# A change to a kernel

A Trainium2 kernel in raw Bass. Each change is traced through the code before it is run; then its result is given, and at the end why.

## The inputs

From the reference program:

~~~python
kernel_name = 'mk_adj_preln_d1_adj_1024_ce7db2'
_drawn_inputs = setup_inputs
def setup_inputs(seed: int = 0):
    np.random.seed(seed)
    _w = jnp.asarray
    def _rec_inputs():
        import jax
        import jax.numpy as jnp
        _gk = jax.random.key(seed)
        x = -0.0003929 + 0.9999 * jax.random.normal(jax.random.fold_in(_gk, 1), (32, 512, 1024), jnp.float32)
        _w = (1.0 + jnp.arange(512, dtype=jnp.float32)) ** -0.5
        _w = _w / _w.mean()
        _pij = jnp.clip(0.0078125 * _w[:, None] * _w[None, :], 0.0, 1.0)
        _a = jax.random.uniform(jax.random.fold_in(_gk, 2), (512, 512)) < _pij
        _a = jnp.logical_or(_a, jnp.swapaxes(_a, -1, -2))
        _a = jnp.logical_or(_a, jnp.eye(512, dtype=bool))
        _af = _a.astype(jnp.float32)
        _af = _af * jax.random.uniform(jax.random.fold_in(_gk, 3), (512, 512), jnp.float32, 0.05, 0.198159)
        adj = _af
        return x, adj
    x, adj = _rec_inputs()
    def _L0_gnn_setup():
        import jax, jax.numpy as jnp
        import numpy as np
        NEG_SLOPE = 0.01
        key = jax.random.key(seed)
        k1, k2, k3, k4, k5 = jax.random.split(key, 5)
        B, C, N, O = (32, 512, 1024, 512)
        x = jax.random.normal(k1, (B, C, N), dtype=jnp.float32)
        wq = jax.random.normal(k2, (C,), dtype=jnp.float32) * (1.0 / np.sqrt(C))
        wk = jax.random.normal(k3, (C,), dtype=jnp.float32) * (1.0 / np.sqrt(C))
        wm = jax.random.normal(k4, (O, C), dtype=jnp.float32) * (1.0 / np.sqrt(C))
        bm = jax.random.normal(k5, (O,), dtype=jnp.float32) * 0.01
        return {'x': x, 'wq': wq, 'wk': wk, 'wm': wm, 'bm': bm}
    _L0_gnn_all = _L0_gnn_setup()
    _L0_gnn_in = {k: v for k, v in _L0_gnn_all.items() if k in ('wq', 'wk', 'bm', )}
    del _L0_gnn_all
    return {
        "x": x,
        "adj": adj,
        "L0_gnn_wq": _L0_gnn_in["wq"],
        "L0_gnn_wk": _L0_gnn_in["wk"],
        "L0_gnn_bm": _L0_gnn_in["bm"],
    }
def setup_inputs(seed=0):
    import zlib
    import numpy as np
    out = dict(_drawn_inputs(seed))
    spreads = {}
    factors = {'L0_gnn_wq': 8.0, 'L0_gnn_wk': 8.0, 'L0_gnn_bm': 6.631}
    for name, (base, spread) in spreads.items():
        noise = np.random.default_rng([zlib.crc32(name.encode()), seed]).standard_normal(out[name].shape)
        drawn = base * np.exp(spread * noise) if base else spread * noise
        out[name] = jnp.asarray(drawn.astype(out[name].dtype))
    for name, factor in factors.items():
        out[name] = (out[name] * factor).astype(out[name].dtype)
    return out
~~~

## The kernel

This version passes the check below. Parts that the changes do not touch are left out, as marked.

~~~python
from contextlib import ExitStack
import concourse.bass as bass
from concourse import mybir
F32 = mybir.dt.float32
F16 = mybir.dt.float16
I32 = mybir.dt.int32
ALU = mybir.AluOpType
ACT = mybir.ActivationFunctionType
AX = mybir.AxisListType
P = 128
H_SCALE = 2.0 ** 10
P_SCALE = 2.0 ** 15
# ... lines 13 to 17 left out
RATIO_CAP = 80.0
def gnn_layer(nc, x, adj, wq, wk, bm, out):
    B, C, N = x.shape
    O = adj.shape[0]
    CT, NT, OT = C // P, N // P, O // P
    HALF = N // 2
# ... lines 24 to 32 stand in the diff
    with ExitStack() as ctx:
        def sb(name, shape, dt=F32):
            return ctx.enter_context(nc.sbuf_tensor(name, shape, dt))
        def bank(name):
            return ctx.enter_context(nc.psum_tensor(name, [P, 512], F32))
        def sem(name):
            return ctx.enter_context(nc.semaphore(name))
        xs = sb("xs", [P, CT, N])
        h_hi = sb("h_hi", [P, 2, CT, N], F16)
        h_lo = sb("h_lo", [P, 2, CT, N], F16)
        h32 = sb("h32", [P, 2, N])
        v_hi = sb("v_hi", [P, 2, NT, O], F16)
        v_lo = sb("v_lo", [P, 2, NT, O], F16)
        p_hi = sb("p_hi", [P, 2, NT, HALF], F16)
        p_lo = sb("p_lo", [P, 2, NT, HALF], F16)
        ab_row = sb("ab_row", [P, 2, N])
        den_row = sb("den_row", [P, 2, N])
# ... lines 50 to 61 stand in the diff
        unscale_q = sb("unscale_q", [P, 2])
        wqk_row = den_out[:, :].rearrange("p (i c) -> p i c", i=2)
        x_second = res[:, :, :].rearrange("p (c h) n -> p c (h n)", h=2)
        scrap_wm = den_row[:, :, :].rearrange("p r (h c) -> p (r h) c", h=2)
        scrap_wqk = y
        wqk_col = sb("wqk_col", [P, 2, CT])
        rows = sb("rows", [P, OT + 2])
        pow2 = sb("pow2", [P, OT + 2])
        inv2 = sb("inv2", [P, OT + 2])
        stats = sb("stats", [P, CT, 2, 6])
        moments = sb("moments", [P, CT, 2])
        var_eps = sb("var_eps", [P, CT])
        rstd = sb("rstd", [P, CT])
        half_y2 = sb("half_y2", [P, CT])
# ... lines 76 to 81 stand in the diff
        logs = sb("logs", [P, 3, NT])
        cols = sb("cols", [P, 2, 3, NT])
        den_part = sb("den_part", [P, 2, NT])
        den = sb("den", [P, NT])
        ab_pad = sb("ab_pad", [P, P])
        ab_col = ab_pad[:, 0:2 * NT].rearrange("p (r t) -> p r t", r=2)
# ... lines 88 to 102 stand in the diff
        s_w = sem("wm_loaded")
        s_x = [sem(f"x_loaded_{c}") for c in range(CT)]
        s_x1 = [sem(f"x1_loaded_{c}") for c in range(CT)]
        s_xr = [sem(f"x_residual_loaded_{k}") for k in range(U)]
        s_id = sem("identity_ready")
        s_abs = sem("abs_sums")
# ... lines 109 to 115 stand in the diff
        s_wh = sem("wmT_hi_ready")
        s_wl = sem("wmT_lo_ready")
        s_ln = sem("ln_chain")
        s_hhi = sem("h_hi_ready")
# ... lines 120 to 126 stand in the diff
        s_dw = sem("den_rows_written")
        s_dr = sem("den_rows_loaded")
        s_dn = sem("denominator_chain")
        s_aw = sem("ab_rows_written")
        s_ar = [sem(f"ab_rows_loaded_{i}") for i in range(2)]
        s_az = sem("ab_pad_zeroed")
        s_aT = sem("ab_transposed")
        s_at = sem("ab_rows_copied")
# ... lines 135 to 139 left out
        s_vhi = sem("v_hi_ready")
        s_vlo = [sem(f"v_split_{i}") for i in range(2)]
        s_acc = sem("unit_accumulated")
        s_y = [sem(f"relu_done_{i}") for i in range(2)]
        s_add = sem("unit_finished")
        s_st = [sem(f"stored_{k}") for k in range(U)]
        def nxt(b, by=1):
            j = b[1] + by
            return (b[0] + j // 2, j % 2)
        def at(b, batch):
            return isinstance(b[0], int) and b == batch
        def cnt(b, per, n):
            return b[0] * (2 * per) + (b[1] * per + n)
        def wait(eng, semaphore, value):
            if not (isinstance(value, int) and value <= 0):
                eng.wait_ge(semaphore, value)
        first, second = (0, 0), (0, 1)
        LN_OPS = 3 + 3 * NEWTON + 2 + 1
        Q_OPS = 7
        DEN_PARTS = 2
        DEN_LEN = N // DEN_PARTS
        D_OPS = NT * DEN_PARTS + 3
        block = ctx.enter_context(nc.Block())
        @block.sync
        def _(sp):
            def channels(b, c):
                return x[b[0] * 2 + b[1], c * P:(c + 1) * P, :]
            def load_x(b, c):
                wait(sp, s_h32, cnt(b, CT, c + 1 - CT))
                sp.dma_start(xs[:, c, :], channels(b, c)).then_inc(s_x[c], 16)
            def tile_of(tensor, b, k):
                hf, ot = divmod(k, OT)
                return tensor[b[0] * 2 + b[1], ot * P:(ot + 1) * P, hf * HALF:(hf + 1) * HALF]
            def load_residual(b, k):
                wait(sp, s_st[k], cnt(b, 16, 0))
                sp.dma_start(res[:, k, :], tile_of(x, b, k)).then_inc(s_xr[k], 16)
            def store(b, k):
                sp.wait_ge(s_add, cnt(b, U, k + 1))
                sp.dma_start(tile_of(out, b, k), res[:, k, :]).then_inc(s_st[k], 16)
            def write_den_rows(b):
                sp.wait_ge(s_exp, cnt(b, 2, 1))
                with nc.allow_non_contiguous_dma(reason="8 floats per partition and row"):
                    sp.dma_start(den_dram.rearrange("r p t -> p r t"), cols[:, b[1], 0:2, :]).then_inc(s_dw, 16)
            def load_den_rows(b):
                sp.wait_ge(s_dw, cnt(b, 16, 16))
                sp.dma_start(den_row[:, :, :].rearrange("p r n -> p (r n)"),
                             den_dram.rearrange("r p t -> (r p t)").partition_broadcast(P)).then_inc(s_dr, 16)
            def write_ab_rows(b):
                sp.wait_ge(s_at, cnt(b, 1, 1))
                sp.dma_start(ab_dram.rearrange("r t p -> (r t) p"), ab_t[:, :]).then_inc(s_aw, 16)
            def load_ab_rows(b):
                sp.wait_ge(s_aw, cnt(b, 16, 16))
                for hf in range(2):
                    nodes = slice(hf * HALF, (hf + 1) * HALF)
                    sp.dma_start(ab_row[:, :, nodes],
                                 ab_dram.rearrange("r t p -> r (t p)")[:, nodes].partition_broadcast(P)).then_inc(s_ar[hf], 16)
# ... lines 196 to 198 left out
            for c in range(CT):
                sp.dma_start(x_second[:, c, :], channels(second, c)).then_inc(s_x1[c], 16)
            write_den_rows(first)
            load_den_rows(first)
            for c in range(CT):
                sp.dma_start(xs[:, c, :], channels((1, 0), c)).then_inc(s_x[c], 16)
            for k in range(U):
                sp.wait_ge(s_h32, CT + k // 2 + 1)
# ... lines 207 to 215 stand in the diff
                        write_ab_rows(nxt(b))
                        load_ab_rows(nxt(b))
                    store(b, k)
                    if one:
                        load_residual(nxt(b), k - 1)
                    if three and k == 4:
                        for c in range(CT):
# ... lines 223 to 231 stand in the diff
                period((i, 0), True, True, True)
                period((i, 1), True, True, True)
            period((PAIRS - 1, 0), True, True, True)
            period((PAIRS - 1, 1), True, True, False)
            period((PAIRS, 0), True, False, False)
            period((PAIRS, 1), False, False, False)
            for k in range(U):
                sp.wait_ge(s_st[k], 16 * B)
        @block.tensor
        def _(pe):
            def transposed_weights():
                pe.wait_ge(s_id, 2)
                for ot in range(OT):
                    pe.wait_ge(s_wm[ot // 2], ot % 2 + 1)
                    for ct in range(CT):
                        mm = pe.transpose(wmT_ps[ct][:, ot * P:(ot + 1) * P],
# ... lines 248 to 272 stand in the diff
                pe.transpose(qmax_ps, qmax_p[:, 0:1].to_broadcast([P, P]), ident[:, :]).then_inc(s_qmT, 1)
# ... lines 274 to 310 stand in the diff
                        pe.wait_ge(s_plo, cnt(b, G, NT * hf + nt + 1))
                    pe.matmul(ps[:, :], v_hi[:, b[1], nt, chans], p_hi[:, hf, nt, :], start=(nt == 0), stop=False)
                    pe.matmul(ps[:, :], v_hi[:, b[1], nt, chans], p_lo[:, hf, nt, :], start=False, stop=False)
                    mm = pe.matmul(ps[:, :], v_lo[:, b[1], nt, chans], p_hi[:, hf, nt, :],
# ... lines 315 to 326 stand in the diff
                    unit(b, k, one)
# ... lines 328 to 348 stand in the diff
            period((0, 1), True, True)
            with pe.Fori(1, PAIRS) as i:
                period((i, 0), True, True)
                period((i, 1), True, True)
            period((PAIRS, 0), True, False)
            period((PAIRS, 1), False, False)
        @block.scalar
        def _(act):
            def load_weights():
                for i, w in enumerate((wq, wk)):
                    act.dma_start(wqk_row[:, i, :], w.partition_broadcast(P)).then_inc(s_wr, 16)
                act.dma_start(wm_nat[:, :, :], adj.rearrange("(t p) c -> p t c", p=P)).then_inc(s_w, 16)
                with nc.allow_non_contiguous_dma(reason="512 weights and biases, once"):
                    for i, w in enumerate((wq, wk)):
                        act.dma_start(wqk_col[:, i, :], w.rearrange("(t p) -> p t", p=P)).then_inc(s_wv, 16)
                    act.dma_start(bias_o[:, :], bm.rearrange("(t p) -> p t", p=P)).then_inc(s_wv, 16)
            def absolute_sums():
                act.wait_ge(s_wr, 16 * 2)
                for i in range(2):
                    act.activation(scrap_wqk[:, i, :], wqk_row[:, i, :], ACT.Abs,
                                   accum_out=rows[:, OT + i:OT + i + 1]).then_inc(s_abs, 1)
                act.wait_ge(s_w, 16)
                for ot in range(OT):
                    act.activation(scrap_wm[:, ot, :], wm_nat[:, ot, :], ACT.Abs,
                                   accum_out=rows[:, ot:ot + 1]).then_inc(s_abs, 1)
# ... lines 374 to 380 stand in the diff
                    wait(act, s_v, cnt(b, NT, -NT))
                src = x_second if at(b, second) else xs
                act.activation(h_hi[:, b[1], ct, :], src[:, ct, :], ACT.Relu, bias=ln_shift[:, b[1], ct:ct + 1],
                               scale=ln_scale[:, b[1], ct:ct + 1]).then_inc(s_hhi, 1)
            def h_full(b, ct):
                wait(act, s_hlo, cnt(b, CT, ct - 1))
                src = x_second if at(b, second) else xs
                act.activation(h32[:, ct % 2, :], src[:, ct, :], ACT.Relu, bias=ln_shift[:, b[1], ct:ct + 1],
                               scale=ln_scale[:, b[1], ct:ct + 1]).then_inc(s_h32, 1)
# ... lines 390 to 392 left out
            def exponentials(b):
                act.wait_ge(s_qc, cnt(b, Q_OPS, Q_OPS))
                act.activation(cols[:, b[1], 0:2, :], logs[:, 0:2, :], ACT.Exp).then_inc(s_exp, 1)
                act.activation(cols[:, b[1], 2, :], logs[:, 2, :], ACT.Exp, scale=1.0 - LEAK).then_inc(s_exp, 1)
            def leak(b, t):
# ... lines 398 to 402 left out
                wait(act, s_plo, cnt(b, G, t - RING + 1 if t >= RING else 0))
                act.activation(ring[t % RING][:, :], ab_row[:, 1, hf * HALF:(hf + 1) * HALF], ACT.Copy,
                               scale=cols[:, b[1], 1, nt:nt + 1]).then_inc(s_lk, 1)
            def p_upper(b, t):
                hf, nt = divmod(t, NT)
                act.wait_ge(s_p, cnt(b, G, t + 1))
                if nt == 0:
                    wait(act, s_acc, cnt(b, U, OT * (hf + 1) - U))
# ... lines 411 to 417 stand in the diff
                if k == 0 and at(b, first):
                    act.wait_ge(s_un, 2)
                act.wait_ge(s_acc, cnt(b, U, k + 1))
                wait(act, s_add, cnt(b, U, k - 1))
                act.activation(y[:, k % 2, :], mix[k % MIX][:, :], ACT.Relu, bias=bias_o[:, ot:ot + 1],
                               scale=unscale_o[:, ot:ot + 1]).then_inc(s_y[k % 2], 1)
            def period(b, one, two):
                h = nxt(b, 2)
                leak(b, NT)
                leak(b, NT + 1)
                for nt in range(NT):
# ... lines 429 to 441 stand in the diff
                    h_full(h, 2)
                    h_full(h, 3)
                relu(b, 4)
                if one:
                    n = nxt(b)
                    leak(n, 0)
                    leak(n, 1)
                    for nt in range(NT):
                        p_upper(n, nt)
                        if nt < NT - 2:
# ... lines 452 to 468 stand in the diff
                h_upper(first, ct)
            h_full_first(2)
            h_full_first(3)
            weights_upper()
            exponentials(first)
            for nt in range(3):
                v_upper(first, nt)
            for ct in range(CT):
                h_upper(second, ct)
                h_full(second, ct)
                v_upper(first, 3 + ct)
            v_upper(first, 7)
# ... lines 481 to 487 stand in the diff
            for nt in range(NT):
                p_upper(first, nt)
                if nt < NT - 2:
                    leak(first, nt + 2)
                if nt % 2 == 0:
                    v_upper(second, 4 + nt // 2)
# ... lines 494 to 501 left out
        def _(dve):
            def weight_scales():
                dve.wait_ge(s_abs, OT + 2)
                dve.tensor_scalar(rows[:, :], rows[:, :], 1e-25, 1e30, ALU.max, ALU.min).then_inc(s_su, 1)
                dve.wait_ge(s_su, 1)
                dve.tensor_scalar(pow2[:, :].bitcast(I32), rows[:, :].bitcast(I32), 0x7F800000, None,
                                  ALU.bitwise_and).then_inc(s_su, 1)
                dve.wait_ge(s_su, 2)
                dve.reciprocal(inv2[:, :], pow2[:, :]).then_inc(s_su, 1)
# ... lines 511 to 518 stand in the diff
                    dve.wait_ge(s_x1[ct], 16)
                else:
                    src = xs
                    dve.wait_ge(s_x[ct], 16 if at(b, first) else cnt(b, 16, 0))
                for s in range(2):
                    ins = dve.bn_stats(stats[:, ct, s, :], src[:, ct, s * HALF:(s + 1) * HALF])
                if ct == CT - 1:
                    ins.then_inc(s_ln, 1)
            def normaliser(b):
                n = [1]
                def link(ins):
                    ins.then_inc(s_ln, 1)
# ... lines 531 to 534 left out
                for ct in range(CT):
                    ins = dve.bn_aggr(moments[:, ct, :], stats[:, ct, :, :].rearrange("p s j -> p (s j)"))
                link(ins)
                link(dve.tensor_scalar(var_eps[:, :], moments[:, :, 1], EPS, None, ALU.add))
                link(dve.tensor_scalar(rstd[:, :].bitcast(I32), var_eps[:, :].bitcast(I32), -0.5, float(0x5F3759DF),
                                       ALU.mult, ALU.add))
                for _ in range(NEWTON):
                    link(dve.scalar_tensor_tensor(out=half_y2[:, :], in0=rstd[:, :], scalar=-0.5, in1=rstd[:, :],
                                                  op0=ALU.mult, op1=ALU.mult))
                    link(dve.tensor_tensor(t_y[:, :], half_y2[:, :], var_eps[:, :], ALU.mult))
                    link(dve.scalar_tensor_tensor(out=rstd[:, :], in0=t_y[:, :], scalar=1.5, in1=rstd[:, :],
                                                  op0=ALU.add, op1=ALU.mult))
                link(dve.tensor_scalar(ln_scale[:, b[1], :], rstd[:, :], H_SCALE, None, ALU.mult))
                dve.scalar_tensor_tensor(out=ln_shift[:, b[1], :], in0=moments[:, :, 0], scalar=-H_SCALE,
                                         in1=rstd[:, :], op0=ALU.mult, op1=ALU.mult).then_inc(s_ln, 1)
                assert n[0] + 1 == LN_OPS
            def h_full_first(ct):
                dve.wait_ge(s_ln, LN_OPS)
                dve.tensor_scalar(h32[:, ct, :], xs[:, ct, :], ln_scale[:, 0, ct:ct + 1],
                                  ln_shift[:, 0, ct:ct + 1], ALU.mult, ALU.add).then_inc(s_h32, 2)
            def h_lower_first(ct):
                dve.wait_ge(s_hhi, ct + 1)
                if ct < 2:
                    src = h32[:, ct, :]
                    dve.wait_ge(s_h32, 2 * (ct + 1))
# ... lines 560 to 562 left out
                dve.scalar_tensor_tensor(out=h_lo[:, 0, ct, :], in0=src, scalar=0.0,
                                         in1=h_hi[:, 0, ct, :], op0=ALU.max, op1=ALU.subtract).then_inc(s_hlo, 1)
            def copy_ab(b):
                dve.wait_ge(s_aT, cnt(b, 1, 1))
                dve.tensor_copy(ab_t[:, :], ab_ps[0:2 * NT, :]).then_inc(s_at, 1)
            def h_lower(b, ct):
                dve.wait_ge(s_hhi, cnt(b, CT, ct + 1))
                dve.wait_ge(s_h32, cnt(b, CT, ct + 1))
                dve.tensor_tensor(h_lo[:, b[1], ct, :], h32[:, ct % 2, :], h_hi[:, b[1], ct, :],
                                  ALU.subtract).then_inc(s_hlo, 1)
# ... lines 573 to 587 stand in the diff
                q_link(b, 4, dve.tensor_reduce(qmax[:, :], qmax_ps, AX.X, ALU.max))
                dve.tensor_scalar(logs[:, 0, :], qk[:, 0, :], qmax[:, 0:1], None, ALU.subtract).then_inc(s_qc, 1)
                dve.tensor_scalar(logs[:, 1, :], qk[:, 0, :], qmax[:, 0:1], LEAK, ALU.subtract,
                                  ALU.mult).then_inc(s_qc, 1)
                dve.tensor_scalar(logs[:, 2, :], qk[:, 1, :], qmax[:, 0:1], RATIO_CAP, ALU.add,
                                  ALU.min).then_inc(s_qc, 1)
            def denominator(b, nt):
# ... lines 595 to 597 left out
                for part in range(DEN_PARTS):
                    done = nt * DEN_PARTS + part
                    nodes = slice(part * DEN_LEN, (part + 1) * DEN_LEN)
                    if done >= DEN_PARTS:
                        dve.wait_ge(s_dn, cnt(b, D_OPS, done + 1 - DEN_PARTS))
                    dve.scalar_tensor_tensor(out=den_out[:, nodes], in0=den_row[:, 0, nodes],
                                             scalar=cols[:, b[1], 2, nt:nt + 1], in1=den_row[:, 1, nodes],
                                             op0=ALU.mult, op1=ALU.max,
                                             accum_out=den_part[:, part, nt:nt + 1]).then_inc(s_dn, 1)
            def row_scales(b):
                dve.wait_ge(s_dn, cnt(b, D_OPS, NT * DEN_PARTS))
                dve.tensor_tensor(den[:, :], den_part[:, 0, :], den_part[:, 1, :], ALU.add).then_inc(s_dn, 1)
# ... lines 610 to 612 left out
                dve.tensor_tensor(ab_col[:, 0, :], cols[:, b[1], 2, :], ab_col[:, 1, :], ALU.mult).then_inc(s_dn, 1)
            def weight(b, t):
# ... lines 615 to 620 left out
                dve.scalar_tensor_tensor(out=ring[t % RING][:, :], in0=ab_row[:, 0, hf * HALF:(hf + 1) * HALF],
                                         scalar=cols[:, b[1], 0, nt:nt + 1], in1=ring[t % RING][:, :],
                                         op0=ALU.mult, op1=ALU.max).then_inc(s_p, 1)
            def p_lower(b, t):
                hf, nt = divmod(t, NT)
                dve.wait_ge(s_phi, cnt(b, G, t + 1))
                dve.scalar_tensor_tensor(out=p_lo[:, hf, nt, :], in0=ring[t % RING][:, :], scalar=P_SCALE,
# ... lines 628 to 636 stand in the diff
                    if nt < NT - 1:
                        weight(b, nt + 1)
# ... lines 639 to 652 stand in the diff
                    h_lower(h, 1)
                if one:
                    copy_ab(nxt(b))
                if two:
                    h_lower(h, 2)
                    h_lower(h, 3)
            def late(b, one, two, three):
                h = nxt(b, 2)
# ... lines 661 to 676 stand in the diff
            normaliser(first)
            weight_scales()
            for ot in range(2):
                dve.tensor_scalar(wm_nat[:, ot, :], wm_nat[:, ot, :], inv2[:, ot:ot + 1], V_BITS,
                                  ALU.mult, ALU.mult).then_inc(s_wm[0], 1)
            h_full_first(0)
# ... lines 683 to 726 stand in the diff
            for nt in range(NT):
                if nt < NT - 1:
                    weight(first, nt + 1)
                p_lower(first, nt)
                if nt % 2 == 0:
                    v_lower(second, 4 + nt // 2)
# ... lines 733 to 745 left out
            early((PAIRS, 0), True, False)
            late((PAIRS, 0), True, False, False)
            early((PAIRS, 1), False, False)
        @block.gpsimd
        def _(pool):
            pool.memset(ident[:, :], 1.0).then_inc(s_id, 1)
# ... lines 752 to 758 stand in the diff
                pool.tensor_scalar(wm_nat[:, ot, :], wm_nat[:, ot, :], inv2[:, ot:ot + 1], V_BITS,
                                   ALU.mult, ALU.mult).then_inc(s_wm[1], 1)
            pool.wait_ge(s_wv, 16 * 3)
# ... lines 762 to 789 stand in the diff
                pool.tensor_tensor(res[:, k, :], res[:, k, :], y[:, k % 2, :], ALU.add).then_inc(s_add, 1)
            def period(b):
                for k in range(U):
                    finish(b, k)
            period((0, 0))
# ... lines 795 to 817 left out
~~~

## The check

Each version is built for the chip and then run in the instruction-level simulator with its race detector on. The run must end, and the outputs must be finite and agree with the reference within bounds. A version can fail by a data race, a semaphore race, a deadlock, NaN or inf, wrong values, a read of memory that it has not written, or a refusal by the build. The simulator fills memory that was never written with NaN and refuses most reads of bytes that still belong to an earlier tile.

## Change 1, to the kernel above

~~~diff
--- before.py
+++ after.py
@@ -24,9 +24,8 @@
     U = 2 * OT
     G = 2 * NT
     RING = 3
-    QG = 32
-    NQ = P // QG
-    QN = N // NQ
+    OH = O // 2
+    QK = 2
     MIX = 4
     assert C == O == 512 and HALF == 512 and B % 2 == 0 and B >= 8
     PAIRS = B // 2 - 1
@@ -50,12 +49,9 @@
         den_out = sb("den_out", [P, N])
         y = sb("y", [P, 2, HALF])
         res = sb("res", [P, U, HALF])
-        wmT_hi = sb("wmT_hi", [P, CT, O], F16)
-        wmT_lo = sb("wmT_lo", [P, CT, O], F16)
+        wmT_hi = sb("wmT_hi", [P, CT, 2, OH + QK], F16)
+        wmT_lo = sb("wmT_lo", [P, CT, 2, OH + QK], F16)
         wm_nat = sb("wm_nat", [P, OT, C])
-        wqk = sb("wqk", [P, CT, QG], F16)
-        select = sb("select", [P, NQ, 2])
-        qk_rows = sb("qk_rows", [P, QN])
         ident = sb("ident", [P, P])
         bias_o = sb("bias_o", [P, OT])
         unscale_o = sb("unscale_o", [P, OT])
@@ -76,6 +72,7 @@
         t_y = sb("t_y", [P, CT])
         ln_scale = sb("ln_scale", [P, 2, CT])
         ln_shift = sb("ln_shift", [P, 2, CT])
+        qk4 = sb("qk4", [P, NT, QK])
         qk = sb("qk", [P, 2, NT])
         qmax_p = sb("qmax_p", [P, 1])
         qmax = sb("qmax", [P, 1])
@@ -88,15 +85,14 @@
         ab_t = sb("ab_t", [2 * NT, P])
         den_dram = nc.dram_tensor("den_rows", (2, P, NT), F32, kind="Internal").ap()
         ab_dram = nc.dram_tensor("ab_rows", (2, NT, P), F32, kind="Internal").ap()
-        mix = [bank(f"mix{i}") for i in range(MIX)]
+        pair = [ctx.enter_context(nc.psum_tensor(f"pair{i}", [P, 2, 512], F32)) for i in range(2)]
+        mix = [pair[i // 2][:, i % 2, :] for i in range(MIX)]
         ring = [bank(f"p_ring{i}") for i in range(RING)]
         small = bank("small")
         wmT_ps = mix
-        assert CT == 4 and NT == 8
-        assert QN == 2 * P and NT == 2 * NQ
-        rows_ps = small[:, 0:QN]
-        ab_ps = small[:, 0:P]
-        qk_ps = small[:, QN:QN + 2 * NT].rearrange("p (c g i) -> p c g i", c=2, i=2)
+        assert CT == 4 and NT == 8 and OT == 4
+        qk_ps = small[:, 0:NT * QK].rearrange("p (t i) -> p t i", i=QK)
+        ab_ps = small[:, 128:128 + P]
         qmax_ps = small[:, 384:384 + P]
         s_wr = sem("wq_wk_rows_loaded")
         s_wv = sem("wq_wk_bm_columns_loaded")
@@ -109,7 +105,6 @@
         s_su = sem("scaling_chain")
         s_wc = sem("wqk_chain")
         s_un = sem("unscales_ready")
-        s_sel = sem("select_ready")
         s_wqk = sem("wqk_ready")
         s_wm = [sem(f"wm_scaled_{i}") for i in range(2)]
         s_wt = sem("wmT_transposed")
@@ -120,7 +115,8 @@
         s_h32 = sem("h32_ready")
         s_h32f = sem("first_h32_upper_channels")
         s_hlo = sem("h_split")
-        s_qk = sem("qk_done")
+        s_qk = sem("first_qk_done")
+        s_qf = sem("first_qk_copied")
         s_qc = sem("q_chain")
         s_qmT = sem("qmax_spread")
         s_exp = sem("exponentials")
@@ -207,9 +203,10 @@
                 load_residual(first, k)
             write_ab_rows(first)
             load_ab_rows(first)
-            write_den_rows(second)
-            load_den_rows(second)
             def period(b, one, two, three):
+                if one:
+                    write_den_rows(nxt(b))
+                    load_den_rows(nxt(b))
                 store(b, 0)
                 for k in range(1, U):
                     if one and k == 4:
@@ -223,9 +220,6 @@
                             load_x(nxt(b, 3), c)
                 if one:
                     load_residual(nxt(b), U - 1)
-                if two:
-                    write_den_rows(nxt(b, 2))
-                    load_den_rows(nxt(b, 2))
             period((0, 0), True, True, True)
             period((0, 1), True, True, True)
             with sp.Fori(1, PAIRS - 1) as i:
@@ -248,25 +242,17 @@
                                           wm_nat[:, ot, ct * P:(ct + 1) * P], ident[:, :])
                         if ot == OT - 1:
                             mm.then_inc(s_wt, 1)
-            def project_qk(b):
-                pe.wait_ge(s_hlo, cnt(b, CT, CT))
-                if at(b, second):
-                    pe.wait_ge(s_qc, 4)
-                else:
-                    wait(pe, s_at, cnt(b, 1, 0))
-                for ct in range(CT):
-                    for part, hp in enumerate((h_hi, h_lo)):
-                        for g in range(NQ):
-                            mm = pe.matmul(rows_ps[g * QG:(g + 1) * QG, :], wqk[:, ct, :],
-                                           hp[:, b[1], ct, g * QN:(g + 1) * QN],
-                                           start=(ct == 0 and part == 0), stop=(ct == CT - 1 and part == 1),
-                                           tile_position=(0, g * QG))
-                mm.then_inc(s_qk, 1)
-            def select_qk(b):
-                pe.wait_ge(s_qc, cnt(b, Q_OPS, 1))
-                for c in range(2):
-                    mm = pe.matmul(qk_ps[:, c, :, :], qk_rows[:, c * P:(c + 1) * P], select[:, :, :],
-                                   start=True, stop=True)
+            def project_first_qk():
+                pe.wait_ge(s_wqk, 2)
+                pe.wait_ge(s_hlo, CT)
+                for nt in range(NT):
+                    for ct in range(CT):
+                        nodes = slice(nt * P, (nt + 1) * P)
+                        hi, lo = h_hi[:, 0, ct, nodes], h_lo[:, 0, ct, nodes]
+                        w_hi, w_lo = wmT_hi[:, ct, 0, OH:], wmT_lo[:, ct, 0, OH:]
+                        pe.matmul(qk_ps[:, nt, :], hi, w_hi, start=(ct == 0), stop=False)
+                        pe.matmul(qk_ps[:, nt, :], hi, w_lo, start=False, stop=False)
+                        mm = pe.matmul(qk_ps[:, nt, :], lo, w_hi, start=False, stop=(ct == CT - 1))
                 mm.then_inc(s_qk, 1)
             def spread_qmax(b):
                 pe.wait_ge(s_qc, cnt(b, Q_OPS, 3))
@@ -274,37 +260,46 @@
             def transpose_ab(b):
                 if at(b, first):
                     pe.wait_ge(s_az, 1)
-                    pe.wait_ge(s_qc, Q_OPS + 4)
                 pe.wait_ge(s_dn, cnt(b, D_OPS, D_OPS))
                 pe.transpose(ab_ps, ab_pad[:, :], ident[:, :]).then_inc(s_aT, 1)
             def v_tile(b, nt):
-                if nt < MIX and at(b, second):
-                    pe.wait_ge(s_vlo[nt % 2], (nt + MIX) // 2 + 1)
-                elif nt < MIX:
-                    wait(pe, s_y[nt % 2], cnt(b, U // 2, (nt + MIX) // 2 + 1 - U))
+                if nt == 0:
+                    pe.wait_ge(s_hlo, cnt(b, CT, CT))
+                if nt < 2 and at(b, second):
+                    pe.wait_ge(s_vlo[nt], NT // 2)
+                elif nt < 2:
+                    for i in range(2):
+                        wait(pe, s_y[i], cnt(b, U // 2, nt + 3 - U))
                 else:
-                    pe.wait_ge(s_vlo[nt % 2], cnt(b, NT // 2, (nt - MIX) // 2 + 1))
-                ps, nodes = mix[nt % MIX], slice(nt * P, (nt + 1) * P)
+                    pe.wait_ge(s_vlo[nt % 2], cnt(b, NT // 2, nt // 2))
+                ps, nodes = pair[nt % 2], slice(nt * P, (nt + 1) * P)
                 for ct in range(CT):
                     if nt == 0 and at(b, first):
-                        pe.wait_ge(s_wl, ct + 1)
+                        pe.wait_ge(s_wl, max(2, ct + 1))
                     hi, lo = h_hi[:, b[1], ct, nodes], h_lo[:, b[1], ct, nodes]
-                    pe.matmul(ps[:, :], hi, wmT_hi[:, ct, :], start=(ct == 0), stop=False)
-                    pe.matmul(ps[:, :], hi, wmT_lo[:, ct, :], start=False, stop=False)
-                    mm = pe.matmul(ps[:, :], lo, wmT_hi[:, ct, :], start=False, stop=(ct == CT - 1))
+                    for half, cols_of in enumerate((OH + QK, OH)):
+                        pe.matmul(ps[:, half, 0:cols_of], hi, wmT_hi[:, ct, half, 0:cols_of],
+                                  start=(ct == 0), stop=False)
+                    for half, cols_of in enumerate((OH + QK, OH)):
+                        pe.matmul(ps[:, half, 0:cols_of], hi, wmT_lo[:, ct, half, 0:cols_of], start=False, stop=False)
+                    for half, cols_of in enumerate((OH + QK, OH)):
+                        mm = pe.matmul(ps[:, half, 0:cols_of], lo, wmT_hi[:, ct, half, 0:cols_of],
+                                       start=False, stop=(ct == CT - 1))
                 mm.then_inc(s_v, 1)
             def unit(b, k, one):
                 hf, ot = divmod(k, OT)
                 if k >= MIX:
                     pe.wait_ge(s_y[k % 2], cnt(b, U // 2, (k - MIX) // 2 + 1))
                 elif one:
-                    pe.wait_ge(s_vlo[k % 2], cnt(nxt(b), NT // 2, (k + MIX) // 2 + 1))
+                    pe.wait_ge(s_vlo[k // 2], cnt(nxt(b), NT // 2, NT // 2))
                 else:
                     pe.wait_ge(s_y[k % 2], cnt(b, U // 2, (k + MIX) // 2 + 1 - U // 2))
                 ps, chans = mix[k % MIX], slice(ot * P, (ot + 1) * P)
                 for nt in range(NT):
-                    if one and k == MIX + 1 and nt == 2:
+                    if one and k == MIX + 1 and nt == 0:
                         transpose_ab(nxt(b))
+                    if one and (k, nt) == ((1, 2) if at(b, first) else (0, 6)):
+                        spread_qmax(nxt(b))
                     if k == 0 and nt < 2:
                         pe.wait_ge(s_vlo[nt], cnt(b, NT // 2, NT // 2))
                     if ot == 0:
@@ -315,12 +310,7 @@
                                    start=False, stop=(nt == NT - 1))
                 mm.then_inc(s_acc, 1)
             def v_phase(b):
-                project_qk(b)
                 for nt in range(NT):
-                    if nt == 2:
-                        select_qk(b)
-                    if nt == 4:
-                        spread_qmax(b)
                     v_tile(b, nt)
             def period(b, one, two):
                 for k in range(U):
@@ -328,21 +318,13 @@
                 if two:
                     v_phase(nxt(b, 2))
             transposed_weights()
-            pe.wait_ge(s_wqk, 1)
-            project_qk(first)
-            pe.wait_ge(s_sel, 3)
-            select_qk(first)
+            project_first_qk()
             for nt in range(NT):
                 if nt == 1:
                     spread_qmax(first)
                 v_tile(first, nt)
-            project_qk(second)
             for nt in range(NT):
-                if nt == 1:
-                    select_qk(second)
-                if nt == 2:
-                    spread_qmax(second)
-                if nt == 3:
+                if nt == 5:
                     transpose_ab(first)
                 v_tile(second, nt)
             period((0, 0), True, True)
@@ -374,7 +356,7 @@
             def weights_upper():
                 for ct in range(CT):
                     act.wait_ge(s_wt, ct + 1)
-                    act.activation(wmT_hi[:, ct, :], wmT_ps[ct][:, :], ACT.Copy).then_inc(s_wh, 1)
+                    act.activation(wmT_hi[:, ct, :, 0:OH], wmT_ps[ct].rearrange("p (h o) -> p h o", h=2), ACT.Copy).then_inc(s_wh, 1)
             def h_upper(b, ct):
                 if ct == 0:
                     act.wait_ge(s_ln, cnt(b, LN_OPS, LN_OPS))
@@ -411,7 +393,10 @@
                 act.activation(p_hi[:, hf, nt, :], ring[t % RING][:, :], ACT.Copy, scale=P_SCALE).then_inc(s_phi, 1)
             def v_upper(b, nt):
                 act.wait_ge(s_v, cnt(b, NT, nt + 1))
-                act.activation(v_hi[:, b[1], nt, :], mix[nt % MIX][:, :], ACT.Copy,
+                ps = pair[nt % 2]
+                if not at(b, first):
+                    act.activation(qk4[:, nt, :], ps[:, 0, OH:OH + QK], ACT.Copy)
+                act.activation(v_hi[:, b[1], nt, :].rearrange("p (h o) -> p h o", h=2), ps[:, :, 0:OH], ACT.Copy,
                                scale=1.0 / H_SCALE).then_inc(s_vhi, 1)
             def relu(b, k):
                 hf, ot = divmod(k, OT)
@@ -429,13 +414,20 @@
                     p_upper(b, NT + nt)
                     if nt < NT - 2:
                         leak(b, NT + nt + 2)
-                    if two and nt in (0, 3, 7):
-                        h_upper(h, (0, 3, 7).index(nt))
-                    if two and nt in (1, 5):
-                        h_full(h, nt // 4)
-                    if nt in (2, 4, 6):
-                        relu(b, nt // 2 - 1)
-                if two:
+                    if one and nt == 3:
+                        exponentials(nxt(b))
+                    if nt == 5:
+                        relu(b, 0)
+                if two:
+                    h_upper(h, 0)
+                    h_full(h, 0)
+                relu(b, 1)
+                if two:
+                    h_upper(h, 1)
+                    h_full(h, 1)
+                relu(b, 2)
+                if two:
+                    h_upper(h, 2)
                     h_upper(h, 3)
                 relu(b, 3)
                 if two:
@@ -452,17 +444,17 @@
                             leak(n, nt + 2)
                         if nt == 0:
                             relu(b, 5)
-                        if nt == 4:
+                        if nt == 3:
                             relu(b, 6)
+                        if nt == 5:
+                            relu(b, 7)
                 else:
                     relu(b, 5)
                     relu(b, 6)
-                relu(b, 7)
+                    relu(b, 7)
                 if two:
                     for nt in range(NT):
                         v_upper(h, nt)
-                        if nt == 4:
-                            exponentials(h)
             load_weights()
             absolute_sums()
             for ct in range(CT):
@@ -481,7 +473,6 @@
             v_upper(second, 0)
             v_upper(second, 1)
             v_upper(second, 2)
-            exponentials(second)
             v_upper(second, 3)
             leak(first, 0)
             leak(first, 1)
@@ -511,8 +502,8 @@
                 dve.wait_ge(s_su, 3)
             def weights_lower(ct):
                 dve.wait_ge(s_wh, ct + 1)
-                dve.tensor_tensor(wmT_lo[:, ct, :], wmT_ps[ct][:, :], wmT_hi[:, ct, :],
-                                  ALU.subtract).then_inc(s_wl, 1)
+                dve.tensor_tensor(wmT_lo[:, ct, :, 0:OH], wmT_ps[ct].rearrange("p (h o) -> p h o", h=2),
+                                  wmT_hi[:, ct, :, 0:OH], ALU.subtract).then_inc(s_wl, 1)
             def statistics(b, ct):
                 if at(b, second):
                     src = x_second
@@ -573,15 +564,16 @@
             def q_link(b, n, ins):
                 ins.then_inc(s_qc, 1)
                 dve.wait_ge(s_qc, cnt(b, Q_OPS, n))
-            def q_rows(b):
-                dve.wait_ge(s_qk, cnt(b, 2, 1))
-                dve.tensor_copy(qk_rows[:, :], rows_ps).then_inc(s_qc, 1)
             def q_head(b):
-                dve.wait_ge(s_qk, cnt(b, 2, 2))
-                for i in range(2):
-                    ins = dve.tensor_copy(qk[:, i, :].rearrange("p (g c) -> p c g", c=2), qk_ps[:, :, :, i])
-                    if i == 0:
-                        q_link(b, 2, ins)
+                if at(b, first):
+                    dve.wait_ge(s_qk, 1)
+                    dve.tensor_copy(qk4[:, :, :], qk_ps).then_inc(s_qf, 1)
+                    dve.wait_ge(s_qf, 1)
+                    dve.wait_ge(s_un, 1)
+                else:
+                    dve.wait_ge(s_vhi, cnt(b, NT, NT))
+                q_link(b, 1, dve.tensor_scalar(qk[:, 0, :], qk4[:, :, 0], unscale_q[:, 0:1], None, ALU.mult))
+                dve.tensor_scalar(qk[:, 1, :], qk4[:, :, 1], unscale_q[:, 1:2], None, ALU.mult).then_inc(s_qc, 1)
                 dve.tensor_reduce(qmax_p[:, :], qk[:, 0, :], AX.X, ALU.max).then_inc(s_qc, 1)
             def q_tail(b):
                 dve.wait_ge(s_qmT, cnt(b, 1, 1))
@@ -628,9 +620,10 @@
                                          in1=p_hi[:, hf, nt, :], op0=ALU.mult, op1=ALU.subtract).then_inc(s_plo, 1)
             def v_lower(b, nt):
                 dve.wait_ge(s_vhi, cnt(b, NT, nt + 1))
-                dve.scalar_tensor_tensor(out=v_lo[:, b[1], nt, :], in0=mix[nt % MIX][:, :], scalar=1.0 / H_SCALE,
-                                         in1=v_hi[:, b[1], nt, :], op0=ALU.mult,
-                                         op1=ALU.subtract).then_inc(s_vlo[nt % 2], 1)
+                dve.scalar_tensor_tensor(out=v_lo[:, b[1], nt, :].rearrange("p (h o) -> p h o", h=2),
+                                         in0=pair[nt % 2][:, :, 0:OH], scalar=1.0 / H_SCALE,
+                                         in1=v_hi[:, b[1], nt, :].rearrange("p (h o) -> p h o", h=2),
+                                         op0=ALU.mult, op1=ALU.subtract).then_inc(s_vlo[nt % 2], 1)
             def half_0(b):
                 weight(b, 0)
                 for nt in range(NT):
@@ -639,14 +632,18 @@
                     p_lower(b, nt)
             def early(b, one, two):
                 h = nxt(b, 2)
+                if one:
+                    q_head(nxt(b))
                 weight(b, NT)
                 for nt in range(NT):
                     if nt < NT - 1:
                         weight(b, NT + nt + 1)
-                    if one:
+                    p_lower(b, NT + nt)
+                    if one and nt == 2:
+                        q_tail(nxt(b))
+                if one:
+                    for nt in range(NT):
                         denominator(nxt(b), nt)
-                    p_lower(b, NT + nt)
-                if one:
                     row_scales(nxt(b))
                 if two:
                     h_lower(h, 0)
@@ -661,16 +658,11 @@
                 if one:
                     half_0(nxt(b))
                 if two:
-                    q_rows(h)
                     for nt in range(NT):
                         v_lower(h, nt)
-                        if nt == 1:
-                            q_head(h)
-                        if nt == 3:
-                            q_tail(h)
-                        if three and 2 <= nt < 2 + CT:
-                            statistics(nxt(b, 3), nt - 2)
-                        if three and nt == 6:
+                        if three and 1 <= nt < 1 + CT:
+                            statistics(nxt(b, 3), nt - 1)
+                        if three and nt == 5:
                             normaliser(nxt(b, 3))
             for ct in range(CT):
                 statistics(first, ct)
@@ -683,44 +675,42 @@
             h_full_first(1)
             for ct in range(CT):
                 h_lower_first(ct)
-            weights_lower(0)
-            weights_lower(1)
-            q_rows(first)
-            weights_lower(2)
-            weights_lower(3)
+            for ct in range(CT):
+                weights_lower(ct)
             q_head(first)
             for ct in range(CT):
                 statistics(second, ct)
             q_tail(first)
+            v_lower(first, 0)
             normaliser(second)
-            v_lower(first, 0)
             v_lower(first, 1)
             v_lower(first, 2)
             denominator(first, 0)
+            h_lower(second, 0)
+            v_lower(first, 3)
             denominator(first, 1)
-            v_lower(first, 3)
+            h_lower(second, 1)
+            v_lower(first, 4)
+            h_lower(second, 2)
+            v_lower(first, 5)
             denominator(first, 2)
-            v_lower(first, 4)
+            h_lower(second, 3)
+            v_lower(first, 6)
             denominator(first, 3)
-            v_lower(first, 5)
+            v_lower(first, 7)
             denominator(first, 4)
-            v_lower(first, 6)
             denominator(first, 5)
-            v_lower(first, 7)
-            q_rows(second)
+            v_lower(second, 0)
             denominator(first, 6)
-            q_head(second)
             denominator(first, 7)
             row_scales(first)
-            v_lower(second, 0)
-            q_tail(second)
-            copy_ab(first)
             v_lower(second, 1)
             statistics((1, 0), 0)
+            v_lower(second, 2)
+            copy_ab(first)
             statistics((1, 0), 1)
-            v_lower(second, 2)
+            v_lower(second, 3)
             statistics((1, 0), 2)
-            v_lower(second, 3)
             statistics((1, 0), 3)
             normaliser((1, 0))
             weight(first, 0)
@@ -752,7 +742,6 @@
             pool.wait_ge(s_id, 1)
             pool.affine_select(out=ident[:, :], in_=ident[:, :], compare_op=ALU.is_equal, fill=0.0, base=0,
                                pattern=[[-1, P]], channel_multiplier=1).then_inc(s_id, 1)
-            pool.memset(wqk[:, :, :], 0.0).then_inc(s_wc, 1)
             pool.memset(ab_pad[:, :], 0.0).then_inc(s_az, 1)
             pool.wait_ge(s_su, 3)
             for ot in range(2, OT):
@@ -762,28 +751,16 @@
             for i in range(2):
                 pool.tensor_scalar(wqk_col[:, i, :], wqk_col[:, i, :], inv2[:, OT + i:OT + i + 1], Q_BITS,
                                    ALU.mult, ALU.mult).then_inc(s_wc, 1)
-            pool.wait_ge(s_wc, 3)
-            hi = wqk[:, :, 0:4].rearrange("p t (i s) -> p s i t", s=2)
-            pool.tensor_copy(hi[:, 0], wqk_col[:, :, :]).then_inc(s_wc, 1)
-            pool.wait_ge(s_wc, 4)
-            pool.tensor_tensor(hi[:, 1], wqk_col[:, :, :], hi[:, 0], ALU.subtract).then_inc(s_wqk, 1)
-            pool.wait_ge(s_id, 2)
-            pairs = ident[:, :].rearrange("p (g j) -> p g j", g=NQ)[:, :, 0:4].rearrange("p g (i s) -> p s g i", s=2)
+            pool.wait_ge(s_wc, 2)
+            hi = wmT_hi[:, :, 0, OH:].rearrange("p t i -> p i t")
+            lo = wmT_lo[:, :, 0, OH:].rearrange("p t i -> p i t")
+            pool.tensor_copy(hi, wqk_col[:, :, :]).then_inc(s_wqk, 1)
+            pool.wait_ge(s_wqk, 1)
+            pool.tensor_tensor(lo, wqk_col[:, :, :], hi, ALU.subtract).then_inc(s_wqk, 1)
             pool.tensor_scalar(unscale_q[:, :], pow2[:, OT:OT + 2], 1.0 / (Q_BITS * H_SCALE), None,
                                ALU.mult).then_inc(s_un, 1)
-            pool.tensor_tensor(select[:, :, :], pairs[:, 0], pairs[:, 1], ALU.add).then_inc(s_sel, 1)
-            pool.wait_ge(s_un, 1)
-            pool.wait_ge(s_sel, 1)
-            for i in range(2):
-                pool.tensor_scalar(select[:, :, i], select[:, :, i], unscale_q[:, i:i + 1], None,
-                                   ALU.mult).then_inc(s_sel, 1)
             pool.tensor_scalar(unscale_o[:, :], pow2[:, 0:OT], 1.0 / (V_BITS * P_SCALE), None,
                                ALU.mult).then_inc(s_un, 1)
-            for ct in range(CT):
-                pool.wait_ge(s_hhi, CT + ct + 1)
-                pool.wait_ge(s_h32, CT + ct + 1)
-                pool.tensor_tensor(h_lo[:, 1, ct, :], h32[:, ct % 2, :], h_hi[:, 1, ct, :],
-                                   ALU.subtract).then_inc(s_hlo, 1)
             def finish(b, k):
                 pool.wait_ge(s_xr[k], cnt(b, 16, 16))
                 pool.wait_ge(s_y[k % 2], cnt(b, U // 2, k // 2 + 1))
~~~

### Trace

1. Inventory, in diff order.
- Constants: `QG, NQ, QN` go; `OH = 256`, `QK = 2` come.
- SBUF: `wmT_hi/lo` become `[P, 4, 2, 258]`; `wqk`, `select`, `qk_rows` go; `qk4 [P, 8, 2]` comes.
- PSUM: `pair[0..1]` of two banks each, `mix` as views; `small` holds `qk_ps` (0:16), `ab_ps` (128:256), `qmax_ps` (384:512).
- Semaphores: `s_sel` goes, `s_qf` comes, `s_qk` counts once.
- SP: den rows of `nxt(b)` move to the period's start.
- PE: `project_first_qk`, wider `v_tile`, `spread_qmax` inside `unit`, removed `s_qc, Q_OPS + 4` wait.
- ACT: `qk4` copy in `v_upper`, `exponentials(nxt(b))` at nt 3, relu and h order.
- DVE: `q_head`, denominators after p_lower, prologue order, `h_lower(second)`.
- Pool: qk weights into `wmT`; second h_lo work gone.

2. Space and shapes. PSUM is 2×2 + 3 + 1 = 8 banks. SBUF gains 64 bytes for wmT and 64 for `qk4`, and loses 256 + 32 + 1024. Each matmul output, `ps[:, half, 0:258]` or `0:256`, lies inside one 2 KiB bank. Legal.

3. Who writes the new columns? Pool writes `wmT_hi[:, :, 0, OH:]` and then lo, each incrementing `s_wqk`; PE takes `pe.wait_ge(s_wqk, 2)` before its first read. The two scalings give `s_wc` = 2, matching `wait_ge(s_wc, 2)` now that the memset is gone. Half 1's columns 256:258 stay unwritten, but `cols_of` is OH there, so nobody reads them. `unscale_q` is the first `s_un` increment on Pool, and DVE waits for 1.

4. Accumulation flags. The Trainium skill's PSUM page says a first matmul clears the bits of its whole bank. In `v_tile` the two halves are different banks, each started once at ct 0. In `project_first_qk` all eight groups share `small`, but they run one after another, so a later start only clears bits of finished groups. Data stays.

5. Bank reuse in `v_tile`. First: thresholds -5 and -4 skip; `s_wl` is at least 2 for ct 0 (banks 0 and 1 read out) and 4 by ct 3, before tile 1 touches banks 2 and 3. Second: nt 0 waits `s_vlo[0] >= 4`, nt 2 waits 4 + 1. Batch (1,0): nt 0 waits both `s_y` for 8 - 5 = 3, that is relu 4 and 5 of (0,0), the last readers of mix0 and mix1; nt 1 waits 4, relu 6 and 7. `unit` k = 0,1 waits all four even `v_lower`s through `s_vlo[k // 2]`, k = 2,3 the odd ones. These match the pairs.

6. Can ACT and DVE collide on a pair? `v_upper` reads qk columns, then v columns and increments `s_vhi`; `v_lower` waits on it, and PE waits on `s_vlo`. Ordered.

7. Is `qk4` safe? Its copy carries no increment, but the next ACT instruction does; the Trainium skill describes ScalarE as a strict FIFO, so `s_vhi >= cnt(b, 8, 8)` in `q_head` covers it. The overwrite: batch b+2's copy happens in period b's v phase, after ACT's `exponentials(b+1)` waited for Q_OPS of b+1, which follows q_head's reads. For second, `exponentials(first)` stands before any `v_upper(second)`. Both directions close.

8. Q count: scale 0 gives 1, scale 1 gives 2, reduce 3, qmax 4, logs 5, 6, 7 = Q_OPS. `logs[:, 2]` reads `qk[:, 1]` after the wait for 4.

9. The `small` bank without the removed wait. `transpose_ab(first)` waits `s_dn` 19, from `row_scales(first)`, which DVE issues after `q_tail(first)` and its waits. `spread_qmax(second)` waits `s_qc` 10, from `q_head(second)` after `copy_ab(first)`. `transpose_ab(second)` at k 5 waits `s_dn` 38, past `q_tail(second)`. PE never writes while DVE reads.

10. Prologue deadlock? `spread_qmax(first)` follows tile 0, which needs only `s_hlo` and `s_wl`, so `q_tail(first)` proceeds, then exponentials, `v_upper`, `v_lower`. `h_full(second, 2)` needs `s_hlo >= 5`, `h_lower(second, 0)`, placed after `v_lower(first, 2)`; ACT has by then issued `h_full(second, 0)`. h_full 3 needs 6, h_lower 1, likewise earlier. `copy_ab(first)` needs the transpose before tile 5; PE reaches it after tile 4, which needs `v_lower(second, 2)`, standing before `copy_ab`. `v_lower(second, 0)` before `row_scales(first)` needs only tile 0. No cycle.

11. Steady deadlock? `early(b)`: `q_head(nxt(b))` needs the previous period's v phase. `spread_qmax` sits at (0,6), or (1,2) for first; those units need half-0 p and `s_vlo`, all issued before `early`. `q_tail` follows p_lower(NT+2); ACT's exponentials follow p_upper(NT+3), whose weight(NT+3) DVE issued in the nt 2 trip before `q_tail`. leak(NT+5) needs p_lower(NT+2), also earlier. Denominators then wait on SP's den rows, first in its period, needing only `s_exp`. `copy_ab` needs unit 5's transpose, reached through relu 0 and 1; h_full 2 and 3 need h_lower 0 and 1, before `copy_ab`. relu 7 at nt 5 needs unit 7, which needs relu 3. Closes.

12. Moved DMA reuse. `load_den_rows(nxt(b))` overwrites `den_row` after `s_exp` of `nxt(b)`, which descends from `q_tail(nxt(b))`, issued after `denominator(b)` and `row_scales(b)` with their `s_dn` waits. `den_dram` was read before `s_dr` of b. `cols[:, parity]` is rewritten after batch b-1's weights, whose results p_upper consumed. The opening lines of `denominator` are left out; its printed accesses fit.

13. Values: hi·hi + hi·lo + lo·hi over ct, node nt·128 + p, scaled by `unscale_q`: the same quantity as the removed select path.

14. Weighing: no fault found. The riskiest access is ACT's uncounted `qk4` write, closed by `s_vhi` on the next in-order ACT instruction and by `exponentials` on `s_qc`. The version is expected to pass; the residue is operand rules and left-out lines.

Verdict before the run: it passes the check (chance of passing: 86 in 100).

### Result

The version passed the check. It also gave the right result on a Trainium2 chip.

## Why change 1 passed

A near version failed with a data race:

~~~text
PsumBankConflict: PSUM bank conflict (core 0): PE WRITE(pair0) and the earlier Activation READ(pair0) both use PSUM bank 1, partitions 0-31, and nothing orders them: the earlier instruction is Activation instruction #20 and engine PE is only synchronized with Activation instructions through #19.
Prior Instruction I-3487 : ACT Activation wait:S[wmT_transposed]>=2 out=[dt.float16@wmT_hi_set+516:[[2064, 128], [258, 2], [1, 256]]] in=[dt.float32@pair0_set+512:[[1024, 128], [1, 512]], 0, 1, 0] func=ActivationFunctionType.Copy  update:S[wmT_hi_ready]++1
[cut]
~~~

From that version to this one:

~~~diff
--- before.py
+++ after.py
@@ -276,5 +276,5 @@
                 for ct in range(CT):
                     if nt == 0 and at(b, first):
-                        pe.wait_ge(s_wl, ct + 1)
+                        pe.wait_ge(s_wl, max(2, ct + 1))
                     hi, lo = h_hi[:, b[1], ct, nodes], h_lo[:, b[1], ct, nodes]
                     for half, cols_of in enumerate((OH + QK, OH)):
~~~

The easiest place to break was the first `v_tile`. `mix` became views of `pair`, so tile 0 now writes banks 0 and 1, `ps[:, half, 0:cols_of]` for both halves, already at ct 0. Those banks still hold the transposed weights `wmT_ps[0]` and `wmT_ps[1]`.

Their readers are `weights_upper(ct)`, which increments `s_wh`, and `weights_lower(ct)`, which waits for `s_wh` at ct + 1 and then increments `s_wl`. So `s_wl` at 2 means both engines have finished with both banks. `pe.wait_ge(s_wl, max(2, ct + 1))` asks for that before the first write. At ct 3 the wait is 4, so tile 1 meets banks 2 and 3 already read out.

The near version waited for `ct + 1`, which is 1 at ct 0 and covers bank 0 only. Its message names PE's write to pair0 and an Activation read at `pair0_set+512`, bank 1, with output `wmT_hi_set+516` and wait `wmT_transposed` at 2. That is `weights_upper(1)`, one instruction past the last that PE was ordered behind.

The rule is in the Trainium skill's page on PSUM: two engines must not touch one bank × quadrant at once. The message enforces it. The near version on the chip: not run.

The trace in hindsight. The forecast was right. Step 5 decided it: it states that `s_wl` is at least 2 at ct 0, with banks 0 and 1 read out, and 4 by ct 3. Step 13 is false in one detail: the removed path multiplied both parts of `wqk` by `h_hi` and by `h_lo` and `select` added the results, lo·lo included, while the new path leaves lo·lo out, so the two are not the same quantity; the values still agreed within the bounds. The other steps hold. Recounted: thresholds -5 and -4, `s_vlo` 4 and 5, `s_y` 3 and 4, `s_dn` 19 and 38, `s_qc` 10, `s_hlo` 5 and 6.

Step 14 named `qk4` as riskiest; the near version's run points to the bank wait of step 5 instead. Step 7 takes completion order from the ScalarE queue being strict FIFO, which the Trainium skill states of the queue; the check raised no race there, and the one chip run gave right values without proving that order. Step 12 rested partly on left-out lines of `denominator`.

To carry over. When a PSUM tile is widened from one bank to two, recount each wait before its first write so that it covers the last readers on every engine of both banks, including one-off prologue users such as transposed weights.
